# A change to a kernel

A Trainium2 kernel in raw Bass. Each change is traced through the code before it is run; then its result is given, and at the end why.

## The inputs

From the reference program:

~~~python
kernel_name = 'mk_macaron_d2_jaxref_r8_a78b52'
~~~

The reference program's inputs, by name, type and shape:

~~~text
L0_attn_x: float32 [16, 256, 128]
L0_attn_qkv_w: float32 [384, 128]
L0_attn_qkv_b: float32 [384]
L0_attn_out_w: float32 [128, 128]
L0_attn_out_b: float32 [128]
L0_ffn_wqkv: float32 [2, 128, 1536]
L0_ffn_q_scale: float32 [2, 64]
L0_ffn_k_scale: float32 [2, 64]
L0_ffn_wo: float32 [2, 512, 128]
L0_ffn_ln_g: float32 [2, 128]
L0_ffn_ln_b: float32 [2, 128]
L0_ffn_w1: float32 [2, 128, 682]
L0_ffn_b1: float32 [2, 682]
L0_ffn_w2: float32 [2, 341, 128]
L0_ffn_b2: float32 [2, 128]
L1_attn_qkv_weight: float32 [384, 128]
L1_attn_proj_weight: float32 [128, 128]
L1_attn_proj_bias: float32 [128]
L1_ffn_wr: float32 [128, 8]
L1_ffn_br: float32 [8]
L1_ffn_w1: float32 [8, 128, 512]
L1_ffn_b1: float32 [8, 512]
L1_ffn_w2: float32 [8, 512, 128]
L1_ffn_b2: float32 [8, 128]
~~~

## The kernel

This version passes the check below. Parts that the changes do not touch are left out, as marked.

~~~python
from contextlib import ExitStack
import numpy as np
# ... lines 3 to 8 stand in the diff
ACT = mybir.ActivationFunctionType
AX = mybir.AxisListType.X
SEQS, T, D = 16, 256, 128
LANES = 2
TURNS = SEQS // LANES
TILES = T // 128
P = 128
HEADS, DH, WIN = 8, 64, 64
INNER = HEADS * DH
# ... lines 18 to 24 left out
AH, ADH = 16, 8
SLOT = 32
O_TILE = (AH - 1) * (ADH + 1) + P
# ... lines 28 to 33 stand in the diff
MASKED = -1e30
LN_SET = "natural_log_exp_and_others"
LN_RATE = dict(x_in=1, mean_ready=1, centered=1, squared=1, var_ready=1, log_var=1, rstd=1, normed=1)
LAYER_RATE = dict(
    h_hi=2, h_lo=2, qk_ready=1, qk_sb=1, v_ready=1, v_sb=1, sq_sb=1, ss=1, ss_max=1, ln_ss=1, rnorm=1,
    t_cos=1, t_sin=1, t_sum=1, qk_rot=1, qkT_ready=1, qT_sb=1, kT_sb=1, q_bf=1, k_bf=1, s_ready=3, s_max=3,
# ... lines 40 to 49 left out
ATTN_RATE = LN_RATE | dict(
# ... lines 51 to 59 stand in the diff
PHASES = [("ffn", ffn_rates()), ("attn", ATTN_RATE), ("ffn", ffn_rates()),
          ("moe", MOE_RATE), ("lin", LIN_RATE), ("moe", MOE_RATE)]
def shape_constants():
# ... lines 63 to 80 left out
    eye = np.eye(P)
# ... lines 82 to 85 left out
    pos = np.arange(T)
    slopes = 0.5 ** np.arange(AH)
    qc, kc = np.zeros((P, T)), np.zeros((P, AH // 4, T))
    lo_q, lo_k = np.zeros((P, 1)), np.zeros((P, 1))
    sgn = np.where(pos < P, 1.0, -1.0)
    for s in range(4):
# ... lines 92 to 98 left out
        lo_q[r + 8:r + 16] = -1.0
# ... lines 100 to 109 stand in the diff
        at[k] = (n, n + v.shape[1])
        n += v.shape[1]
    return np.concatenate([v.astype(np.float32) for v in parts.values()], 1), at
def build(nc, io, at):
    ctx = ExitStack()
    with ctx:
        def sb(name, shape, dt=F32, on=ctx):
            return on.enter_context(nc.sbuf_tensor(name, shape, dt))
        def sem(name):
            return ctx.enter_context(nc.semaphore(name))
        lanes = range(LANES)
        R = [ctx.enter_context(nc.psum_tensor(f"psum{L}", [P, 4, 512], F32)) for L in lanes]
        X = sb("x_all", [P, SEQS, T])
        Xl = [sb(f"x{L}", [P, T]) for L in lanes]
        Y = [sb(f"y{L}", [P, T + 1]) for L in lanes]
        cen = [sb(f"centered{L}", [P, T]) for L in lanes]
# ... lines 126 to 128 left out
        work = [sb(f"work{L}", [P, 6144]) for L in lanes]
        A = [w[:, 0:2048] for w in work]
        B = [w[:, 2048:4096] for w in work]
        C = [w[:, 4096:6144] for w in work]
        sm = [sb(f"small{L}", [P, 256]) for L in lanes]
# ... lines 134 to 142 left out
        ones = sb("mean_weights", [P, P])
        one_col = sb("one_col", [P, 2])
        eps = sb("eps", [P, 1])
        half_ln = sb("half_ln", [P, 1])
        eye = sb("eye", [P, P])
# ... lines 148 to 155 left out
        slopeb = sb("slope_eye_bf", [P, AH, P], BF16)
# ... lines 157 to 163 stand in the diff
        lb_ = sb("lin_out_bias", [P, 1])
        lnb = sb("ln_b", [P, DEPTH])
        lng = sb("ln_g", [P, DEPTH])
# ... lines 167 to 175 stand in the diff
        aw_hi, aw_lo = sb("attn_w_hi", [P, AW], F32R), sb("attn_w_lo", [P, AW], F32R)
# ... lines 177 to 181 left out
        hh = [sb(f"h_hi{L}", [P, T], F32R) for L in lanes]
        hl = [sb(f"h_lo{L}", [P, T], F32R) for L in lanes]
        oh = [sb(f"o_hi{L}", [P, 4, T], F32R) for L in lanes]
        ol = [sb(f"o_lo{L}", [P, 4, T], F32R) for L in lanes]
        with ExitStack() as ffn_only:
# ... lines 187 to 189 left out
            Vw = [sb(f"v{L}", [P, TILES * HEADS * (DH + 1) + P], F32, ffn_only) for L in lanes]
# ... lines 191 to 211 stand in the diff
            base["x_out"] += 1
            rate = PHASES[ph][1]
            def value(name, k=1):
                return turn * rate[name] + (base[name] + k)
            return value
# ... lines 217 to 222 left out
            return C[L][:, (t % 4) * 512:(t % 4 + 1) * 512]
# ... lines 224 to 234 stand in the diff
            for q in range(4):
                sp.dma_start(xin[:, 8 * q:8 * q + 8, :], x_t[:, 8 * q:8 * q + 8, :]).then_inc(x_loaded, 16)
            sp.wait_ge(pads, 3)
            for l in range(DEPTH):
                sp.dma_start(raw_qkv[:, l, :], io["wqkv"][l]).then_inc(w_loaded, 16)
# ... lines 240 to 242 left out
                for g in range(2):
                    a = o2 - o1 + g * HC * P
                    sp.dma_start(r[:, a:a + HID], io["w1"][l][:, g * HID:(g + 1) * HID]).then_inc(w_loaded, 16)
                for c in range(HC):
                    n = min(P, HID - c * P)
                    a = o3 - o1 + c * P
                    sp.dma_start(r[0:n, a:a + P], io["w2"][l][c * P:c * P + n, :]).then_inc(w_loaded, 16)
# ... lines 250 to 259 stand in the diff
                sp.dma_start(out_t[:, 4 * q:4 * q + 4, :], xin[:, 4 * q:4 * q + 4, :]).then_inc(stored, 16)
            sp.wait_ge(stored, 16 * 8)
        def load_small(eng):
            n = 0
            def load(dst, src):
                nonlocal n
                n += 1
                eng.dma_start(dst, src, allow_slow_non_contiguous=True).then_inc(small_loaded, 16)
# ... lines 268 to 276 left out
            for l in range(DEPTH):
                for g in range(2):
                    for c in range(HC):
                        m = min(P, HID - c * P)
# ... lines 281 to 293 stand in the diff
# ... lines 294 to 297 left out
            pool.memset(ones[:, :], 1.0 / D).then_inc(ready, 1)
# ... lines 299 to 304 stand in the diff
            def ffn(ph):
                with pool.Fori(0, TURNS) as turn:
                    v = counter(ph, turn)
                    for l in range(DEPTH):
                        for L in lanes:
# ... lines 310 to 313 left out
                            for g in range(4):
                                for s in range(2):
                                    o_, i_ = slice(32 * s, 32 * s + 32), slice(32 - 32 * s, 64 - 32 * s)
                                    last = pool.tensor_tensor(
                                        b[:, g, :, o_], a[:, g, :, i_],
                                        t[:, g, o_].unsqueeze(1).to_broadcast([P, HEADS, 32]), ALU.mult)
# ... lines 320 to 325 stand in the diff
                act.wait_ge(S["centered"][L], v("centered", k))
                act.activation(sqr[L][:, :], cen[L][:, :], ACT.Square).then_inc(S["squared"][L], 1)
# ... lines 328 to 333 left out
            def layer_norm(v, k):
                for L in lanes:
                    ln_stages(v, k, L)
                for L in lanes:
                    ln_rstd(v, k, L)
# ... lines 339 to 388 left out
            def attn(ph):
                with act.Fori(0, TURNS) as turn:
# ... lines 391 to 398 left out
                    for t in range(AH):
                        for L in lanes:
# ... lines 401 to 403 left out
                            act.activation(APT(L, t), R[L][:, t % 3, :], ACT.Exp).then_inc(S["p_sb"][L], 1)
# ... lines 405 to 424 stand in the diff
                    act.preload_act_table_set(LN_SET)
                    layer_norm(v, 1)
                    for L in lanes:
                        act.wait_ge(S["qk_ready"][L], v("qk_ready", 1))
                        act.activation(A[L][:, 0:T], R[L][:, 0, 0:T], ACT.Relu).then_inc(S["qT_sb"][L], 1)
                        act.wait_ge(S["v_ready"][L], v("v_ready", 1))
                        act.activation(A[L][:, T:3 * T], R[L][:, 1, :], ACT.Relu).then_inc(S["v_sb"][L], 1)
            def load(dst, src):
                act.dma_start(dst, src, allow_slow_non_contiguous=True).then_inc(c_loaded, 16)
# ... lines 434 to 436 left out
            load(lo_q[:, :], const("lo_q"))
# ... lines 438 to 444 stand in the diff
# ... lines 445 to 447 left out
            act.wait_ge(ready, 6)
            act.wait_ge(xT_sb, 8)
# ... lines 450 to 458 stand in the diff
            def link(ins):
                steps[0] += 1
                ins.then_inc(chain, 1)
                dve.wait_ge(chain, steps[0])
            def split(hi, lo, src):
                link(dve.tensor_copy(hi, src))
                return dve.tensor_tensor(lo, src, hi.bitcast(F32), ALU.subtract)
# ... lines 466 to 480 left out
            for q in range(8):
# ... lines 482 to 488 stand in the diff
                link(dve.tensor_scalar(Tq[:, c, :], part("qc"), bq[:, c:c + 1], None, ALU.add))
# ... lines 490 to 509 left out
                dve.tensor_tensor(cen[L][:, :], src, R[L][:, 3, 0:T], ALU.subtract).then_inc(S["centered"][L], 1)
# ... lines 511 to 514 left out
                dve.tensor_tensor(cen[L][:, :], cen[L][:, :], rst[L][:, :], ALU.mult).then_inc(S["normed"][L], 1)
                dve.wait_ge(S["normed"][L], v("normed", k))
                dve.tensor_copy(hh[L][:, :], cen[L][:, :]).then_inc(S["h_hi"][L], 1)
# ... lines 518 to 538 left out
                            dve.tensor_copy(hh[L][:, :], Y[L][:, 0:T]).then_inc(S["h_hi"][L], 1)
# ... lines 540 to 558 left out
                            dve.tensor_tensor(C[L], C[L], B[L], ALU.add).then_inc(S["t_sum"][L], 1)
# ... lines 560 to 593 left out
                            dve.tensor_copy(mT[L][0:2 * HEADS, :], R[L][0:2 * HEADS, 2, 0:T]).then_inc(S["mT_sb"][L], 1)
# ... lines 595 to 627 left out
                            dve.tensor_copy(oh[L][:, 0:HC, :], U[L][:, :, :]).then_inc(S["u_hi"][L], 1)
# ... lines 629 to 645 left out
            def ln_front(ph, v, turn):
                x_in(v, turn)
                for L in lanes:
                    dve.wait_ge(S["x_in"][L], v("x_in"))
                    center(v, 1, L, Xl[L][:, :])
                for L in lanes:
                    normed_split(v, 1, 1, L)
            def attn(ph):
                with dve.Fori(0, TURNS) as turn:
# ... lines 655 to 711 left out
                    for L in lanes:
# ... lines 713 to 768 stand in the diff
                    ln_front(ph, v, turn)
                    for L in lanes:
                        dve.wait_ge(S["s_ready"][L], v("s_ready"))
                        dve.tensor_tensor(B[L][:, 0:P], R[L][:, 2, 0:P], block[:, :], ALU.mult).then_inc(S["m_hi"][L], 1)
# ... lines 773 to 788 left out
                    for L in lanes:
                        dve.wait_ge(S["proj_ready"][L], v("proj_ready"))
                        dve.scalar_tensor_tensor(out=X[:, turn * LANES + L, :], in0=R[L][:, 0, 0:T], scalar=lb_[:, 0:1],
                                                 in1=Xl[L][:, :], op0=ALU.add, op1=ALU.add).then_inc(S["x_out"][L], 1)
# ... lines 793 to 797 left out
# ... lines 798 to 810 stand in the diff
                    .then_inc(xo_sb, 1)
        @block_.tensor
        def _(pe):
            def three(out, w_hi, w_lo, x_hi, x_lo, first, last):
                pe.matmul(out, w_hi, x_hi, start=first, stop=False)
                pe.matmul(out, w_lo, x_hi, start=False, stop=False)
                return pe.matmul(out, w_hi, x_lo, start=False, stop=last)
            def mean(v, k, L, src):
# ... lines 819 to 823 left out
            def outer_norm(v):
                for L in lanes:
                    pe.wait_ge(S["x_in"][L], v("x_in"))
                    mean(v, 1, L, Xl[L][:, :])
                for L in lanes:
                    var(v, 1, L)
            pe.wait_ge(c_loaded, 16 * N_C)
            for q in range(8):
                if q % 2 == 0:
                    pe.wait_ge(x_loaded, 16 * 4)
                for n in range(4):
# ... lines 835 to 841 stand in the diff
# ... lines 842 to 971 left out
            def attn(ph):
                wq, wk, wv, wo = 0, 4 * P, 8 * P, 9 * P
                with pe.Fori(0, TURNS) as turn:
# ... lines 975 to 1046 left out
                    for L in lanes:
# ... lines 1048 to 1050 left out
                        last.then_inc(S["oT_ready"][L], 1)
                    for L in lanes:
                        pe.wait_ge(S["oT_lo"][L], v("oT_lo"))
# ... lines 1054 to 1106 stand in the diff
                    v = counter(ph, turn)
                    outer_norm(v)
                    for L in lanes:
                        pe.wait_ge(S["h_lo"][L], v("h_lo"))
                        three(R[L][:, 0, 0:T], lw_hi[:, wq:wq + P], lw_lo[:, wq:wq + P], hh[L][:, :], hl[L][:, :],
                              True, True).then_inc(S["qk_ready"][L], 1)
                        for t in range(TILES):
                            ts_, ws = slice(t * P, (t + 1) * P), slice(wkv, wkv + 2 * P)
# ... lines 1115 to 1134 left out
                              True, True).then_inc(S["proj_ready"][L], 1)
# ... lines 1136 to 1145 stand in the diff
                for n in range(4):
# ... lines 1147 to 1154 left out
    consts, at = shape_constants()
    w = f["L0_attn_qkv_w"].reshape(AH, 3, ADH, D)
    bias = f["L0_attn_qkv_b"].reshape(AH, 3, ADH)
# ... lines 1158 to 1164 left out
    lin_w = np.concatenate([f["L1_attn_qkv_weight"], f["L1_attn_proj_weight"]], 0).T
# ... lines 1166 to 1172 left out
        ew2=f["L1_ffn_w2"], eb2=f["L1_ffn_b2"])
    arrays = {k: np.ascontiguousarray(a) for k, a in arrays.items()}
    nc = bacc.Bacc("TRN2", target_bir_lowering=False, num_devices=1)
    io = {k: nc.dram_tensor(f"in_{k}", a.shape, F32, kind="ExternalInput").ap() for k, a in arrays.items()}
# ... lines 1177 to 1180 left out
~~~

## The check

Each version is built for the chip and then run in the instruction-level simulator with its race detector on. The run must end, and the outputs must be finite and agree with the reference within bounds. A version can fail by a data race, a semaphore race, a deadlock, NaN or inf, wrong values, a read of memory that it has not written, or a refusal by the build. The simulator fills memory that was never written with NaN and refuses most reads of bytes that still belong to an earlier tile.

## Change 1, to the kernel above

~~~diff
--- before.py
+++ after.py
@@ -3,6 +3,7 @@
 import concourse.bass as bass
 from concourse import mybir
 F32 = mybir.dt.float32
+I32 = mybir.dt.int32
 F32R = mybir.dt.float32r
 BF16 = mybir.dt.bfloat16
 ALU = mybir.AluOpType
@@ -28,6 +29,12 @@
 ROW_POS, ROW_ONE, ROW_MHI, ROW_MLO = 24, 25, 26, 27
 NE, EF = 8, 512
 EC = EF // P
+TT = SEQS * TILES
+BACK = 4
+ROWS = TT + NE - 1
+SLOTS = ROWS * P
+PAIRS = SEQS // 2
+EW = EF + EC * P + EC
 LH = 32
 LDH = D // LH
 EPS = 1e-5
@@ -51,9 +58,7 @@
     h_hi=1, h_lo=1, qk_ready=1, t_cos=2, qT_sb=2, qk_rot=2, v_ready=1, v_sb=1, s_ready=4, s_max=4, m_hi=1, m_lo=1,
     mT_ready=1, mT_sb=1, st_ready=AH, p_sb=AH, o_ready=AH, o_rec=1, o_sb=1, oT_ready=1, oT_hi=1, oT_lo=1,
     proj_ready=1, x_out=1)
-MOE_RATE = LN_RATE | dict(
-    h_hi=1, h_lo=1, qk_ready=1, ss=1, ss_max=1, t_cos=1, t_sin=1, t_sum=1, qk_rot=1, qkT_ready=1, mT_sb=1,
-    mT_ready=1, up_ready=NE, gelu_sb=NE, u_hi=NE, u_lo=NE, down_ready=NE, u_sb=NE + 1, oT_ready=1, x_out=1)
+MOE_RATE = dict(x_out=1)
 LIN_RATE = LN_RATE | dict(
     h_hi=1, h_lo=1, qk_ready=1, v_ready=1, qT_sb=1, v_sb=1, s_ready=1, m_hi=1, m_lo=1, o_ready=1,
     t_sum=1, o_rec=1, o_sb=1, oT_hi=1, oT_lo=1, proj_ready=1, x_out=1)
@@ -100,10 +105,12 @@
         lo_k[r + 16:r + 24] = -1.0
     slope_eye = np.concatenate([-2.0 * m * eye for m in slopes], 1)
     block = (p // LDH == f // LDH).astype(np.float32)
-    order = np.tile(np.arange(NE, 0, -1), (P, TILES))
+    order = np.tile(np.arange(NE, 0, -1), (P, TT))
+    before = (p < f).astype(np.float32)
+    row_no = np.tile(np.repeat(np.arange(ROWS), NE), (P, 1))
     parts = dict(rot=rot, masks=np.concatenate([st0, st1, s0, s1], 1), relu=np.concatenate([relu_pf, relu_fp], 1),
                  qc=qc, sel=sel.reshape(P, -1), slope_eye=slope_eye,
-                 eye=eye, kc=kc.reshape(P, -1), lo_q=lo_q, lo_k=lo_k, block=block, order=order,
+                 eye=eye, kc=kc.reshape(P, -1), lo_q=lo_q, lo_k=lo_k, block=block, order=order, before=before, row_no=row_no,
                  parity=np.stack([np.arange(P) < DH, np.arange(P) >= DH], 1))
     at, n = {}, 0
     for k, v in parts.items():
@@ -157,7 +164,6 @@
         lo_q, lo_k = sb("lo_q", [P, 1]), sb("lo_k", [P, 1])
         Tq, Tk = sb("q_rows", [P, 4, T]), sb("k_rows", [P, 4, T])
         block = sb("block", [P, P])
-        order = sb("order", [P, TILES, NE])
         bq, bk = sb("bias_q", [P, 4]), sb("bias_k", [P, 4])
         bv = sb("bias_v", [P, D])
         ab = sb("attn_out_bias", [P, 1])
@@ -167,9 +173,8 @@
         b1 = sb("b1", [P, DEPTH, 2 * HC])
         b2 = sb("b2", [P, DEPTH])
         wr = sb("router", [P, NE])
-        br = sb("router_bias", [P, TILES, NE])
-        eb1 = sb("expert_b1", [P, NE, EC])
-        eb2 = sb("expert_b2", [NE, D])
+        wr_eye = sb("router_eye", [P, NE + P])
+        br = sb("router_bias", [P, NE])
         AW = 4 * P * 2 + 2 * P
         LW = 4 * P
         FW = 3 * INNER + 4 * P + 2 * HC * P + HC * P
@@ -191,21 +196,58 @@
             V = [w[:, 0:TILES * HEADS * (DH + 1)].rearrange("p (t h d) -> p t h d", t=TILES, h=HEADS) for w in Vw]
             fw_hi = sb("ffn_w_hi", [P, DEPTH, FW], F32R, ffn_only)
             fw_lo = sb("ffn_w_lo", [P, DEPTH, FW], F32R, ffn_only)
-        ew_hi = sb("expert_w_hi", [P, 2, NE, EF], F32R)
-        ew_lo = sb("expert_w_lo", [P, 2, NE, EF], F32R)
+        ew = sb("expert_w", [P, NE, EW])
+        eb1 = sb("expert_b1", [P, NE, EC])
+        eb2 = sb("expert_b2", [P, NE, D])
+        order = sb("order", [P, TT, NE])
+        before = sb("rows_before", [P, P])
+        row_no = sb("row_no", [P, ROWS, NE])
+        beforeb = sb("rows_before_bf", [P, P], BF16)
+        onesb = sb("ones_bf", [P, P], BF16)
+        score = sb("scores", [P, TT, NE])
+        pick = sb("picked", [P, TT, NE])
+        pickb = sb("picked_bf", [P, TT, NE], BF16)
+        rt = [sb(f"route{n}", [P, TT, NE]) for n in range(3)]
+        top = sb("top", [P, TT])
+        posf = sb("position_f", [P, TT])
+        pos = sb("position", [P, TT], I32)
+        ecount = sb("expert_counts", [P, 8, NE])
+        eint = sb("expert_counts_int", [P, NE], I32)
+        row_ge = sb("row_ge", [P, ROWS, NE])
+        rowf = sb("row_expert_f", [P, ROWS])
+        rowe = sb("row_expert", [P, ROWS], I32)
+        hrows = work[1][:, 0:TT * D].rearrange("p (t d) -> p t d", d=D)
+        mh = [work[0][:, 1024 + 512 * n:1536 + 512 * n] for n in range(2)]
+        mq = [work[0][:, 2048 + 512 * n:2560 + 512 * n] for n in range(2)]
+        wbuf = [work[0][:, 3072 + EW * n:3072 + EW * (n + 1)] for n in range(2)]
+        xtile = [sb(f"tile_x{n}", [P, D]) for n in range(4)]
+        xT = [sb(f"tile_xT{n}", [P, P]) for n in range(2)]
+        gT = [sb(f"tile_g{n}", [P, EC, P]) for n in range(2)]
+        yrow = [sb(f"tile_y{n}", [P, D]) for n in range(2)]
         lw_hi, lw_lo = sb("lin_w_hi", [P, LW], F32R), sb("lin_w_lo", [P, LW], F32R)
         o1, o2, o3 = 3 * INNER, 3 * INNER + 4 * P, 3 * INNER + 4 * P + 2 * HC * P
         xin = work[0][:, 0:4096].rearrange("p (n d) -> p n d", d=D)
         raw_qkv = work[1][:, 0:2 * o1].rearrange("p (l n) -> p l n", l=2)
         raw_rest = [work[0][:, 4096:4096 + FW - o1], work[1][:, 2 * o1:2 * o1 + FW - o1]]
-        raw_lin = work[0][:, NE * EF:NE * EF + LW]
+        raw_lin = work[0][:, 0:LW]
         part = lambda name: stage[:, at[name][0]:at[name][1]]
-        raw_e = [work[L][:, 0:NE * EF].rearrange("p (e f) -> p e f", e=NE) for L in lanes]
+        Wb = [ew[:, :, 0:EF], ew[:, :, EF:EF + EC * P], ew[:, :, EF + EC * P:EW]]
+        bank = lambda n: R[n // 4][:, n % 4, :]
         S = {name: [sem(f"{name}{L}") for L in lanes] for name in sorted(set().union(*[r for _, r in PHASES]))}
         x_loaded, w_loaded, small_loaded, c_loaded = sem("x_loaded"), sem("w_loaded"), sem("small_loaded"), sem("c_loaded")
         pads, ready, xT_ready, xT_sb = sem("pads"), sem("ready"), sem("xT_ready"), sem("xT_sb")
         lbw, fold, chain = sem("lbw"), sem("fold"), sem("chain")
-        ew_loaded, ew_split = sem("ew_loaded"), sem("ew_split")
+        lw_loaded, lw_split, ew_loaded = sem("lw_loaded"), sem("lw_split"), sem("ew_loaded")
+        m_mean, m_cen, m_sq, m_var, m_log, m_rstd, m_h = [sem(f"moe_{n}") for n in
+            ("mean", "centered", "squared", "var", "log", "rstd", "normed")]
+        m_routed, m_score, m_rows, m_pick, m_rank, m_pos = [sem(f"moe_{n}") for n in
+            ("routed", "score", "rows", "pick", "rank", "pos")]
+        m_scattered, m_xt, m_xT, m_w, m_up, m_g = [sem(f"moe_{n}") for n in
+            ("scattered", "tile_t", "tile_T", "tile_w", "up", "gelu")]
+        m_down, m_y, m_yT = [sem(f"moe_{n}") for n in ("down", "y", "y_T")]
+        m_xin = [sem(f"moe_tile_in{n}") for n in range(4)]
+        m_yout = [sem(f"moe_y_out{n}") for n in range(2)]
+        m_back = [sem(f"moe_back{n}") for n in range(BACK)]
         xo_ready, xo_sb, stored = sem("xo_ready"), sem("xo_sb"), sem("stored")
         def counter(ph, turn):
             base = {n: sum(r.get(n, 0) for _, r in PHASES[:ph]) * TURNS for n in S}
@@ -224,11 +266,14 @@
         def AV(L):
             return Vw[L][:, 0:TILES * AH * (ADH + 1)]\
                 .rearrange("p (t h d) -> p t h d", t=TILES, h=AH)
-        def EG(L):
-            return A[L][:, 0:EC * T].rearrange("p (c t) -> p c t", c=EC)
+        def const(name):
+            return io["consts"][:, at[name][0]:at[name][1]]
         block_ = ctx.enter_context(nc.Block())
-        N_C = 8 + 12
-        N_SMALL = 26
+        N_C = 7 + 12
+        N_SMALL = 23
+        N_ZERO = 2
+        h_sorted = nc.dram_tensor("h_sorted", (SLOTS, D), F32).ap()
+        y_sorted = nc.dram_tensor("y_sorted", (SLOTS, D), F32).ap()
         @block_.sync
         def _(sp):
             x_t = io["x"].rearrange("b (n p) d -> p (b n) d", p=P)
@@ -250,10 +295,35 @@
             for L in lanes:
                 v = counter(3, 0)
                 sp.wait_ge(S["x_out"][L], v("x_out", 0))
-            sp.dma_start(raw_e[0], io["ew1"].rearrange("e h f -> h e f")).then_inc(ew_loaded, 16)
-            sp.dma_start(raw_e[1].rearrange("p e (c n) -> p e c n", c=EC),
-                         io["ew2"].rearrange("e (c p) n -> p e c n", p=P)).then_inc(ew_loaded, 16)
-            sp.dma_start(raw_lin, io["lin_w"]).then_inc(ew_loaded, 16)
+            sp.dma_start(raw_lin, io["lin_w"]).then_inc(lw_loaded, 16)
+            sp.dma_start(order[:, :, :].rearrange("p t e -> p (t e)"), const("order")).then_inc(lw_loaded, 16)
+            sp.dma_start(before[:, :], const("before")).then_inc(lw_loaded, 16)
+            sp.dma_start(row_no[:, :, :].rearrange("p r e -> p (r e)"), const("row_no")).then_inc(lw_loaded, 16)
+            sp.dma_start(Wb[0], io["ew1"].rearrange("e h f -> h e f")).then_inc(ew_loaded, 16)
+            for e in range(NE):
+                sp.dma_start(Wb[1][:, e, :].rearrange("p (c n) -> p c n", c=EC),
+                             io["ew2"][e].rearrange("(c p) n -> p c n", p=P)).then_inc(ew_loaded, 16)
+            sp.dma_start(eb1[:, :, :], io["eb1"].rearrange("e (c p) -> p e c", p=P), allow_slow_non_contiguous=True)                .then_inc(ew_loaded, 16)
+            sp.dma_start(eb2[:, :, :].rearrange("p e d -> p (e d)"),
+                         io["eb2"].rearrange("e d -> (e d)").partition_broadcast(P)).then_inc(ew_loaded, 16)
+            def moe(n):
+                for j in range(ROWS):
+                    i = n * ROWS + j
+                    if j == 0:
+                        sp.wait_ge(m_scattered, 16 * TT * (n + 1))
+                    if i >= 4:
+                        sp.wait_ge(m_xt, i - 3)
+                    sp.dma_start(xtile[i % 4][:, :], h_sorted[j * P:(j + 1) * P, :]).then_inc(m_xin[i % 4], 16)
+                    if j >= 3:
+                        sp.wait_ge(m_y, i - 2)
+                        sp.dma_start(y_sorted[(j - 3) * P:(j - 2) * P, :], yrow[(i - 3) % 2][:, :])\
+                            .then_inc(m_yout[(i - 3) % 2], 16)
+                for j in range(ROWS - 3, ROWS):
+                    i = n * ROWS + j
+                    sp.wait_ge(m_y, i + 1)
+                    sp.dma_start(y_sorted[j * P:(j + 1) * P, :], yrow[i % 2][:, :]).then_inc(m_yout[i % 2], 16)
+            moe(0)
+            moe(1)
             out_t = io["out"].rearrange("b (n p) d -> p (b n) d", p=P)
             for q in range(8):
                 sp.wait_ge(xo_sb, q + 1)
@@ -281,13 +351,8 @@
                         load(b1[0:m, l, g * HC + c:g * HC + c + 1],
                              io["b1"][l, g * HID + c * P:g * HID + c * P + m].rearrange("(p a) -> p a", a=1))
             load(wr[:, :], io["wr"])
-            load(br[:, 0, :], io["br"].partition_broadcast(P))
-            load(br[:, 1, :], io["br"].partition_broadcast(P))
-            load(eb1[:, :, :], io["eb1"].rearrange("e (c p) -> p e c", p=P))
-            load(eb2[:, :], io["eb2"])
+            load(br[:, :], io["br"].partition_broadcast(P))
             assert n == N_SMALL, n
-        def const(name):
-            return io["consts"][:, at[name][0]:at[name][1]]
         @block_.gpsimd
         def _(pool):
             for l in range(DEPTH):
@@ -299,6 +364,11 @@
             pool.memset(one_col[:, :], 1.0).then_inc(ready, 1)
             pool.memset(eps[:, :], EPS).then_inc(ready, 1)
             pool.memset(half_ln[:, :], float(8.0 * np.log(2.0))).then_inc(ready, 1)
+            pool.wait_ge(ready, 4)
+            some = lambda n: ones[:, :].unsqueeze(1).to_broadcast([P, n, D])
+            pool.dma_start(h_sorted[0:TT * P, :].rearrange("(t p) d -> p t d", p=P), some(TT)).then_inc(small_loaded, 16)
+            pool.dma_start(h_sorted[TT * P:SLOTS, :].rearrange("(t p) d -> p t d", p=P), some(NE - 1))\
+                .then_inc(small_loaded, 16)
             for L in lanes:
                 pool.memset(Y[L][:, :], 0.0).then_inc(S["x_out"][L], 1)
                 pool.memset(Vw[L][:, :], 1.0).then_inc(ready, 1)
@@ -320,6 +390,21 @@
                             last.then_inc(S["t_sin"][L], 1)
             ffn(0)
             ffn(2)
+            def moe(n):
+                pool.wait_ge(m_rows, PAIRS * (n + 1))
+                pool.wait_ge(m_pos, n + 1)
+                for t in range(TT):
+                    pool.indirect_dma_start(out=h_sorted, out_offset=bass.IndirectOffsetOnAxis(ap=pos[:, t:t + 1], axis=0),
+                                            in_=hrows[:, t, :], in_offset=None).then_inc(m_scattered, 16)
+                pool.wait_ge(m_scattered, 16 * TT * (n + 1))
+                for q in range(2):
+                    pool.wait_ge(m_yout[q], 16 * len(range(q, ROWS * (n + 1), 2)))
+                for t in range(TT):
+                    pool.indirect_dma_start(out=hrows[:, t, :], out_offset=None, in_=y_sorted,
+                                            in_offset=bass.IndirectOffsetOnAxis(ap=pos[:, t:t + 1], axis=0))\
+                        .then_inc(m_back[t // (TT // BACK)], 16)
+            moe(0)
+            moe(1)
         @block_.scalar
         def _(act):
             def ln_stages(v, k, L, src_free=None):
@@ -405,20 +490,36 @@
                     for L in lanes:
                         act.wait_ge(S["oT_ready"][L], v("oT_ready", 1))
                         act.activation(hh[L][:, :], R[L][:, 0, 0:T], ACT.Copy).then_inc(S["oT_hi"][L], 1)
-            def moe(ph):
-                with act.Fori(0, TURNS) as turn:
-                    v = counter(ph, turn)
-                    act.preload_act_table_set(LN_SET)
-                    layer_norm(v, 1)
-                    for e in range(NE):
-                        for L in lanes:
-                            act.wait_ge(S["up_ready"][L], v("up_ready", e + 1))
-                            if e:
-                                act.wait_ge(S["u_lo"][L], v("u_lo", e))
-                            for c in range(EC):
-                                last = act.activation(EG(L)[:, c, :], R[L][:, c // 2, (c % 2) * T:(c % 2 + 1) * T],
-                                                      ACT.Gelu, bias=eb1[:, e, c:c + 1])
-                            last.then_inc(S["gelu_sb"][L], 1)
+            def moe(n):
+                act.preload_act_table_set(LN_SET)
+                for k in range(PAIRS + 1):
+                    if k < PAIRS:
+                        i = n * PAIRS + k
+                        act.wait_ge(m_cen, i + 1)
+                        act.activation(mq[i % 2][:, :], mh[i % 2][:, :], ACT.Square).then_inc(m_sq, 1)
+                    if k >= 1:
+                        i = n * PAIRS + k - 1
+                        act.wait_ge(m_routed, i + 1)
+                        for b in range(2):
+                            last = act.activation(hrows[:, 4 * (k - 1) + 2 * b:4 * (k - 1) + 2 * b + 2, :],
+                                                  bank(4 + 2 * (i % 2) + b)[:, 0:2 * (NE + P)]
+                                                  .rearrange("p (t d) -> p t d", t=2)[:, :, NE:NE + P], ACT.Copy)
+                        last.then_inc(m_rows, 1)
+                    if k < PAIRS:
+                        i = n * PAIRS + k
+                        act.wait_ge(m_var, i + 1)
+                        act.activation(mq[i % 2][:, :], bank(2 + i % 2), ACT.Ln, bias=eps[:, 0:1]).then_inc(m_log, 1)
+                        act.wait_ge(m_log, i + 1)
+                        act.activation(mq[i % 2][:, :], mq[i % 2][:, :], ACT.Exp, scale=-0.5).then_inc(m_rstd, 1)
+                for j in range(ROWS):
+                    i = n * ROWS + j
+                    act.wait_ge(m_up, i + 1)
+                    if i >= 2:
+                        act.wait_ge(m_down, i - 1)
+                    for c in range(EC):
+                        last = act.activation(gT[i % 2][:, c, :], bank(2 + i % 2)[:, c * P:(c + 1) * P], ACT.Gelu,
+                                              bias=wbuf[i % 2][:, EF + EC * P + c:EF + EC * P + c + 1])
+                    last.then_inc(m_g, 1)
             def lin(ph):
                 with act.Fori(0, TURNS) as turn:
                     v = counter(ph, turn)
@@ -438,7 +539,6 @@
             load(lo_k[:, :], const("lo_k"))
             load(block[:, :], const("block"))
             load(parity[:, :], const("parity"))
-            load(order[:, :, :].rearrange("p t e -> p (t e)"), const("order"))
             for l in range(DEPTH):
                 for g, name in enumerate(("q_scale", "k_scale")):
                     load(scl[:, l, g, 0, :], io[name][l].partition_broadcast(P))
@@ -450,9 +550,9 @@
             ffn(0)
             attn(1)
             ffn(2)
-            moe(3)
+            moe(0)
             lin(4)
-            moe(5)
+            moe(1)
         @block_.vector
         def _(dve):
             steps = [0]
@@ -482,7 +582,9 @@
                 dve.wait_ge(xT_ready, q + 1)
                 dve.tensor_copy(X[:, 2 * q:2 * q + 2, :].rearrange("p s t -> p (s t)"), R[q // 4][:, q % 4, :])\
                     .then_inc(xT_sb, 1)
-            dve.wait_ge(small_loaded, 16 * N_SMALL)
+            dve.wait_ge(small_loaded, 16 * (N_SMALL + N_ZERO))
+            link(dve.tensor_copy(wr_eye[:, 0:NE], wr[:, :]))
+            link(dve.tensor_copy(wr_eye[:, NE:NE + P], eye[:, :]))
             link(split(aw_hi[:, :], aw_lo[:, :], raw_small[:, :]))
             link(dve.tensor_scalar(bq[:, :], bq[:, :], float(ADH) ** -0.5, None, ALU.mult))
             for c in range(4):
@@ -713,56 +815,101 @@
                         dve.wait_ge(S["proj_ready"][L], v("proj_ready"))
                         dve.scalar_tensor_tensor(out=X[:, turn * LANES + L, :], in0=R[L][:, 1, 0:T], scalar=ab[:, 0:1],
                                                  in1=Xl[L][:, :], op0=ALU.add, op1=ALU.add).then_inc(S["x_out"][L], 1)
-            def moe(ph):
-                with dve.Fori(0, TURNS) as turn:
-                    v = counter(ph, turn)
-                    ln_front(ph, v, turn)
-                    for L in lanes:
-                        s3 = lambda a: sm[L][:, a:a + TILES * NE].rearrange("p (t e) -> p t e", t=TILES)
-                        bc = lambda a: sm[L][:, a:a + TILES].unsqueeze(2).to_broadcast([P, TILES, NE])
-                        dve.wait_ge(S["qk_ready"][L], v("qk_ready"))
-                        dve.tensor_tensor(s3(0), R[L][:, 3, 0:TILES * NE].rearrange("p (t e) -> p t e", t=TILES),
-                                          br[:, :, :], ALU.add).then_inc(S["ss"][L], 1)
-                        dve.wait_ge(S["ss"][L], v("ss"))
-                        dve.tensor_reduce(sm[L][:, 16:18], s3(0), AX, ALU.max).then_inc(S["ss_max"][L], 1)
-                        dve.wait_ge(S["ss_max"][L], v("ss_max"))
-                        dve.tensor_tensor(s3(32), s3(0), bc(16), ALU.is_ge).then_inc(S["t_cos"][L], 1)
-                        dve.wait_ge(S["t_cos"][L], v("t_cos"))
-                        dve.tensor_tensor(s3(48), s3(32), order[:, :, :], ALU.mult).then_inc(S["t_sin"][L], 1)
-                        dve.wait_ge(S["t_sin"][L], v("t_sin"))
-                        dve.tensor_reduce(sm[L][:, 18:20], s3(48), AX, ALU.max).then_inc(S["t_sum"][L], 1)
-                        dve.wait_ge(S["t_sum"][L], v("t_sum"))
-                        dve.tensor_tensor(s3(64), s3(48), bc(18), ALU.is_ge).then_inc(S["qk_rot"][L], 1)
-                    for L in lanes:
-                        dve.wait_ge(S["qkT_ready"][L], v("qkT_ready"))
-                        dve.tensor_copy(B[L][0:NE, 0:T], R[L][0:NE, 3, T:2 * T]).then_inc(S["mT_sb"][L], 1)
-                    for L in lanes:
-                        dve.wait_ge(S["mT_ready"][L], v("mT_ready"))
-                        dve.tensor_copy(B[L][:, T:2 * T], R[L][:, 3, 0:T]).then_inc(S["u_sb"][L], 1)
-                    for e in range(NE):
-                        for L in lanes:
-                            dve.wait_ge(S["gelu_sb"][L], v("gelu_sb", e + 1))
-                            if e:
-                                dve.wait_ge(S["down_ready"][L], v("down_ready", e))
-                            dve.tensor_copy(oh[L][:, :, :], EG(L)).then_inc(S["u_hi"][L], 1)
-                            dve.wait_ge(S["u_hi"][L], v("u_hi", e + 1))
-                            dve.tensor_tensor(ol[L][:, :, :], EG(L), oh[L][:, :, :].bitcast(F32), ALU.subtract)\
-                                .then_inc(S["u_lo"][L], 1)
-                        for L in lanes:
-                            dve.wait_ge(S["down_ready"][L], v("down_ready", e + 1))
-                            dve.wait_ge(S["u_sb"][L], v("u_sb", e + 1))
-                            for t in range(TILES):
-                                acc = B[L][:, T + t * P:T + (t + 1) * P]
-                                last = dve.scalar_tensor_tensor(
-                                    out=acc, in0=R[L][:, 2, t * P:(t + 1) * P],
-                                    scalar=sm[L][:, 64 + t * NE + e:65 + t * NE + e], in1=acc,
-                                    op0=ALU.mult, op1=ALU.add)
-                            last.then_inc(S["u_sb"][L], 1)
-                    for L in lanes:
-                        dve.wait_ge(S["oT_ready"][L], v("oT_ready"))
-                        dve.scalar_tensor_tensor(out=X[:, turn * LANES + L, :], in0=R[L][:, 3, 0:T], scalar=0.5,
-                                                 in1=Xl[L][:, :], op0=ALU.mult, op1=ALU.add)\
-                            .then_inc(S["x_out"][L], 1)
+            def moe(n):
+                for L in lanes:
+                    v = counter(3 + 2 * n, 0)
+                    dve.wait_ge(S["x_out"][L], v("x_out", 0))
+                for k in range(PAIRS + 2):
+                    if k < PAIRS:
+                        i = n * PAIRS + k
+                        dve.wait_ge(m_mean, i + 1)
+                        if i >= 2:
+                            dve.wait_ge(m_routed, i - 1)
+                        dve.tensor_tensor(mh[i % 2][:, :], X[:, 2 * k:2 * k + 2, :].rearrange("p s t -> p (s t)"),
+                                          bank(i % 2), ALU.subtract).then_inc(m_cen, 1)
+                    if 1 <= k <= PAIRS:
+                        i = n * PAIRS + k - 1
+                        dve.wait_ge(m_rstd, i + 1)
+                        dve.tensor_tensor(mh[i % 2][:, :], mh[i % 2][:, :], mq[i % 2][:, :], ALU.mult).then_inc(m_h, 1)
+                    if k >= 2:
+                        i = n * PAIRS + k - 2
+                        dve.wait_ge(m_rows, i + 1)
+                        for b in range(2):
+                            t0 = 4 * (k - 2) + 2 * b
+                            last = dve.tensor_tensor(score[:, t0:t0 + 2, :],
+                                                     bank(4 + 2 * (i % 2) + b)[:, 0:2 * (NE + P)]
+                                                     .rearrange("p (t d) -> p t d", t=2)[:, :, 0:NE],
+                                                     br[:, :].unsqueeze(1).to_broadcast([P, 2, NE]), ALU.add)
+                        last.then_inc(m_score, 1)
+                dve.wait_ge(m_score, PAIRS * (n + 1))
+                every = lambda a: a.unsqueeze(2).to_broadcast([P, TT, NE])
+                link(dve.tensor_reduce(top[:, :], score[:, :, :], AX, ALU.max))
+                link(dve.tensor_tensor(pick[:, :, :], score[:, :, :], every(top[:, :]), ALU.is_ge))
+                link(dve.tensor_tensor(score[:, :, :], pick[:, :, :], order[:, :, :], ALU.mult))
+                link(dve.tensor_reduce(top[:, :], score[:, :, :], AX, ALU.max))
+                link(dve.tensor_tensor(pick[:, :, :], score[:, :, :], every(top[:, :]), ALU.is_ge))
+                dve.tensor_copy(pickb[:, :, :], pick[:, :, :]).then_inc(m_pick, 1)
+                dve.wait_ge(m_rank, n + 1)
+                by_e = lambda a: a.rearrange("p (t e) -> p e t", e=NE)
+                count = rt[0][:, :, :].rearrange("p t e -> p (t e)").rearrange("p (e t) -> p e t", e=NE)
+                upto = rt[1][:, :, :].rearrange("p t e -> p (t e)").rearrange("p (e t) -> p e t", e=NE)
+                flat = lambda a: a[:, :, :].rearrange("p t e -> p (t e)")
+                link(dve.tensor_copy(count, by_e(bank(1)[:, 0:TT * NE])))
+                link(dve.tensor_tensor_scan(flat(rt[1]), flat(rt[0]), flat(rt[0]), 0.0, ALU.add, ALU.bypass))
+                link(dve.tensor_tensor(flat(rt[0]), flat(rt[1]), flat(rt[0]), ALU.subtract))
+                end, begin, num, pad, pend, pbeg, shift, _ = [ecount[:, q, :] for q in range(8)]
+                link(dve.memset(ecount[:, :, :], 0.0))
+                link(dve.tensor_copy(end, upto[:, :, TT - 1]))
+                link(dve.tensor_copy(begin[:, 1:NE], end[:, 0:NE - 1]))
+                link(dve.tensor_tensor(num, end, begin, ALU.subtract))
+                link(dve.tensor_scalar(eint[:, :], num, float(P - 1), None, ALU.add))
+                link(dve.tensor_scalar(eint[:, :], eint[:, :], 7, None, ALU.arith_shift_right))
+                link(dve.tensor_copy(pad, eint[:, :]))
+                link(dve.tensor_tensor_scan(pend, pad, pad, 0.0, ALU.add, ALU.bypass))
+                link(dve.tensor_tensor(pbeg, pend, pad, ALU.subtract))
+                link(dve.scalar_tensor_tensor(out=shift, in0=pbeg, scalar=float(P), in1=begin, op0=ALU.mult,
+                                              op1=ALU.subtract))
+                link(dve.tensor_tensor(count, count, shift.unsqueeze(2).to_broadcast([P, NE, TT]), ALU.add))
+                by_t = flat(rt[0]).rearrange("p (e t) -> p t e", e=NE)
+                link(dve.tensor_tensor(rt[2][:, :, :], bank(0)[:, 0:TT * NE].rearrange("p (t e) -> p t e", e=NE), by_t,
+                                       ALU.add))
+                link(dve.tensor_tensor(rt[2][:, :, :], rt[2][:, :, :], pick[:, :, :], ALU.mult))
+                link(dve.tensor_reduce(posf[:, :], rt[2][:, :, :], AX, ALU.add))
+                dve.tensor_copy(pos[:, :], posf[:, :]).then_inc(m_pos, 1)
+                over = row_ge[:, :, :]
+                link(dve.tensor_tensor(over, row_no[:, :, :], pend.unsqueeze(1).to_broadcast([P, ROWS, NE]), ALU.is_ge))
+                link(dve.tensor_reduce(rowf[:, :], over, AX, ALU.add))
+                link(dve.tensor_scalar(rowe[:, :], rowf[:, :], float(NE - 1), None, ALU.min))
+                def weights(j):
+                    i = n * ROWS + j
+                    if i >= 2:
+                        dve.wait_ge(m_down, i - 1)
+                    e = dve.value_load(rowe[0:1, j:j + 1], min_val=0, max_val=NE - 1)
+                    dve.tensor_copy(wbuf[i % 2][:, :], ew[:, bass.ds(e, 1), :].rearrange("p a n -> p (a n)"))\
+                        .then_inc(m_w, 1)
+                    return e
+                chosen = {0: weights(0)}
+                for k in range(ROWS + 1):
+                    if k < ROWS:
+                        i = n * ROWS + k
+                        dve.wait_ge(m_xt, i + 1)
+                        if i >= 2:
+                            dve.wait_ge(m_up, i - 1)
+                        dve.tensor_copy(xT[i % 2][:, :], bank(i % 2)[:, 0:P]).then_inc(m_xT, 1)
+                    if k >= 1:
+                        i = n * ROWS + k - 1
+                        dve.wait_ge(m_down, i + 1)
+                        if i >= 2:
+                            dve.wait_ge(m_yout[i % 2], 16 * (i // 2))
+                        dve.tensor_tensor(yrow[i % 2][:, :], bank(4 + i % 2)[:, 0:P],
+                                          eb2[:, bass.ds(chosen[k - 1], 1), :].rearrange("p a d -> p (a d)"), ALU.add)\
+                            .then_inc(m_y, 1)
+                    if k + 1 < ROWS:
+                        chosen[k + 1] = weights(k + 1)
+                for s in range(SEQS):
+                    dve.wait_ge(m_yT, n * SEQS + s + 1)
+                    dve.scalar_tensor_tensor(out=X[:, s, :], in0=bank(s % 4)[:, 0:T], scalar=0.5, in1=X[:, s, :],
+                                             op0=ALU.mult, op1=ALU.add).then_inc(S["x_out"][s % LANES], 1)
             def lin(ph):
                 with dve.Fori(0, TURNS) as turn:
                     v = counter(ph, turn)
@@ -798,13 +945,15 @@
             for L in lanes:
                 link(dve.memset(Vw[L][:, :], 1.0))
             ffn(2)
-            dve.wait_ge(ew_loaded, 48)
-            for w in range(2):
-                link(split(ew_hi[:, w], ew_lo[:, w], raw_e[w]))
-            split(lw_hi[:, :], lw_lo[:, :], raw_lin).then_inc(ew_split, 1)
-            moe(3)
+            dve.wait_ge(lw_loaded, 64)
+            link(dve.tensor_copy(beforeb[:, :], before[:, :]))
+            link(dve.memset(onesb[:, :], 1.0))
+            dve.wait_ge(ew_loaded, 16 * (NE + 3))
+            link(dve.tensor_copy(Wb[2], eb1[:, :, :]))
+            split(lw_hi[:, :], lw_lo[:, :], raw_lin).then_inc(lw_split, 1)
+            moe(0)
             lin(4)
-            moe(5)
+            moe(1)
             for q in range(8):
                 dve.wait_ge(xo_ready, q + 1)
                 dve.tensor_copy(xin[:, 4 * q:4 * q + 4, :].rearrange("p n d -> p (n d)"), R[q // 4][:, q % 4, :])\
@@ -835,7 +984,7 @@
                     last = pe.transpose(R[q // 4][:, q % 4, n * P:(n + 1) * P], xin[:, 4 * q + n, :], eye[:, :])
                 last.then_inc(xT_ready, 1)
             pe.wait_ge(w_loaded, 16 * 7 * DEPTH)
-            pe.wait_ge(small_loaded, 16 * N_SMALL)
+            pe.wait_ge(small_loaded, 16 * (N_SMALL + N_ZERO))
             pe.wait_ge(xT_sb, 8)
             for l in range(DEPTH):
                 for c in range(2 * HC):
@@ -1054,53 +1203,72 @@
                         ws = slice(wo, wo + P)
                         three(R[L][:, 1, 0:T], aw_hi[:, ws], aw_lo[:, ws], hh[L][:, :], hl[L][:, :], True, True)\
                             .then_inc(S["proj_ready"][L], 1)
-            def moe(ph):
-                with pe.Fori(0, TURNS) as turn:
-                    v = counter(ph, turn)
-                    outer_norm(v)
-                    for L in lanes:
-                        pe.wait_ge(S["h_lo"][L], v("h_lo"))
-                        for t in range(TILES):
-                            last = pe.matmul(R[L][:, 3, t * NE:(t + 1) * NE], cen[L][:, t * P:(t + 1) * P], wr[:, :],
-                                             start=True, stop=True)
-                        last.then_inc(S["qk_ready"][L], 1)
-                    for L in lanes:
-                        pe.wait_ge(S["qk_rot"][L], v("qk_rot"))
-                        for t in range(TILES):
-                            a = 64 + t * NE
-                            last = pe.transpose(R[L][0:NE, 3, T + t * P:T + (t + 1) * P], sm[L][:, a:a + NE], eye[:, :])
-                        last.then_inc(S["qkT_ready"][L], 1)
-                    for L in lanes:
-                        pe.wait_ge(S["mT_sb"][L], v("mT_sb"))
-                        for t in range(TILES):
-                            last = pe.matmul(R[L][:, 3, t * P:(t + 1) * P], B[L][0:NE, t * P:(t + 1) * P], eb2[:, :],
-                                             start=True, stop=True)
-                        last.then_inc(S["mT_ready"][L], 1)
-                    for e in range(NE + 1):
-                        for L in lanes:
-                            if e < NE:
-                                if e:
-                                    pe.wait_ge(S["gelu_sb"][L], v("gelu_sb", e))
-                                for c in range(EC):
-                                    ws = slice(c * P, (c + 1) * P)
-                                    last = three(R[L][:, c // 2, (c % 2) * T:(c % 2 + 1) * T], ew_hi[:, 0, e, ws],
-                                                 ew_lo[:, 0, e, ws], hh[L][:, :], hl[L][:, :], True, True)
-                                last.then_inc(S["up_ready"][L], 1)
-                        for L in lanes:
-                            if e:
-                                pe.wait_ge(S["u_lo"][L], v("u_lo", e))
-                                pe.wait_ge(S["u_sb"][L], v("u_sb", e))
-                                for t in range(TILES):
-                                    for c in range(EC):
-                                        ws, ts_ = slice(c * P, (c + 1) * P), slice(t * P, (t + 1) * P)
-                                        last = three(R[L][:, 2, ts_], oh[L][:, c, ts_], ol[L][:, c, ts_],
-                                                     ew_hi[:, 1, e - 1, ws], ew_lo[:, 1, e - 1, ws], c == 0, c == EC - 1)
-                                last.then_inc(S["down_ready"][L], 1)
-                    for L in lanes:
-                        pe.wait_ge(S["u_sb"][L], v("u_sb", NE + 1))
-                        for t in range(TILES):
-                            last = pe.transpose(R[L][:, 3, t * P:(t + 1) * P], B[L][:, T + t * P:T + (t + 1) * P], eye[:, :])
-                        last.then_inc(S["oT_ready"][L], 1)
+            def moe(n):
+                for L in lanes:
+                    v = counter(3 + 2 * n, 0)
+                    pe.wait_ge(S["x_out"][L], v("x_out", 0))
+                for k in range(PAIRS + 2):
+                    if k < PAIRS:
+                        i = n * PAIRS + k
+                        if i >= 2:
+                            pe.wait_ge(m_cen, i - 1)
+                        pe.matmul(bank(i % 2), ones[:, :], X[:, 2 * k:2 * k + 2, :].rearrange("p s t -> p (s t)"),
+                                  start=True, stop=True).then_inc(m_mean, 1)
+                    if 1 <= k <= PAIRS:
+                        i = n * PAIRS + k - 1
+                        pe.wait_ge(m_sq, i + 1)
+                        if i >= 2:
+                            pe.wait_ge(m_log, i - 1)
+                        pe.matmul(bank(2 + i % 2), ones[:, :], mq[i % 2][:, :], start=True, stop=True).then_inc(m_var, 1)
+                    if k >= 2:
+                        i = n * PAIRS + k - 2
+                        pe.wait_ge(m_h, i + 1)
+                        if i >= 2:
+                            pe.wait_ge(m_score, i - 1)
+                        for t in range(4):
+                            o = (t % 2) * (NE + P)
+                            last = pe.matmul(bank(4 + 2 * (i % 2) + t // 2)[:, o:o + NE + P],
+                                             mh[i % 2][:, t * P:(t + 1) * P], wr_eye[:, :], start=True, stop=True)
+                        last.then_inc(m_routed, 1)
+                pe.wait_ge(m_pick, n + 1)
+                pk = pickb[:, :, :].rearrange("p t e -> p (t e)")
+                pe.matmul(bank(0)[:, 0:TT * NE], beforeb[:, :], pk, start=True, stop=True)
+                pe.matmul(bank(1)[:, 0:TT * NE], onesb[:, :], pk, start=True, stop=True).then_inc(m_rank, 1)
+                pe.wait_ge(m_pos, n + 1)
+                for k in range(ROWS + 2):
+                    if k < ROWS:
+                        i = n * ROWS + k
+                        pe.wait_ge(m_xin[i % 4], 16 * (i // 4 + 1))
+                        if i >= 2:
+                            pe.wait_ge(m_xT, i - 1)
+                        pe.transpose(bank(i % 2)[:, 0:P], xtile[i % 4][:, :], eye[:, :]).then_inc(m_xt, 1)
+                    if k >= 2:
+                        i = n * ROWS + k - 2
+                        pe.wait_ge(m_g, i + 1)
+                        if i >= 2:
+                            pe.wait_ge(m_y, i - 1)
+                        for c in range(EC):
+                            last = pe.matmul(bank(4 + i % 2)[:, 0:P], gT[i % 2][:, c, :],
+                                             wbuf[i % 2][:, EF + c * P:EF + (c + 1) * P], start=c == 0, stop=c == EC - 1)
+                        last.then_inc(m_down, 1)
+                    if 1 <= k <= ROWS:
+                        i = n * ROWS + k - 1
+                        pe.wait_ge(m_xT, i + 1)
+                        pe.wait_ge(m_w, i + 1)
+                        if i >= 2:
+                            pe.wait_ge(m_g, i - 1)
+                        for c in range(EC):
+                            last = pe.matmul(bank(2 + i % 2)[:, c * P:(c + 1) * P], wbuf[i % 2][:, c * P:(c + 1) * P],
+                                             xT[i % 2][:, :], start=True, stop=True)
+                        last.then_inc(m_up, 1)
+                for s in range(SEQS):
+                    i = n * SEQS + s
+                    pe.wait_ge(m_back[s * BACK // SEQS], 16 * (n + 1) * (TT // BACK))
+                    if s >= 4:
+                        pe.wait_ge(S["x_out"][s % LANES], counter(3 + 2 * n, (s - 4) // LANES)("x_out", 1))
+                    for t in range(TILES):
+                        last = pe.transpose(bank(s % 4)[:, t * P:(t + 1) * P], hrows[:, TILES * s + t, :], eye[:, :])
+                    last.then_inc(m_yT, 1)
             def lin(ph):
                 wq, wkv, wp = 0, P, 3 * P
                 with pe.Fori(0, TURNS) as turn:
@@ -1136,10 +1304,10 @@
             ffn(0)
             attn(1)
             ffn(2)
-            pe.wait_ge(ew_split, 1)
-            moe(3)
+            pe.wait_ge(lw_split, 1)
+            moe(0)
             lin(4)
-            moe(5)
+            moe(1)
             for L in lanes:
                 pe.wait_ge(S["x_out"][L], counter(len(PHASES) - 1, TURNS)("x_out", 0))
             for q in range(8):
~~~

### Trace

1. Hunks, in order.
- I32, TT=32, BACK=4, ROWS=32+8-1=39, SLOTS=4992, PAIRS=8 and EW=512+512+4=1028 appear. MOE_RATE shrinks to `x_out`.
- Constants: `order` widens to 256 columns; `before` [128,128] and `row_no` [128,312] are new.
- SBUF: `order`, `eb1`, `eb2` move to after the ffn_only block; `wr_eye` is added and `br` loses a dimension. ew_hi/ew_lo give way to `ew`, routing buffers and tile rings. hrows, mh, mq and wbuf are views of work.
- Semaphores m_*, lw_*, ew_loaded; DRAM `h_sorted`, `y_sorted`; N_C 19, N_SMALL 23, N_ZERO 2.
- SP loads weights late and streams tiles; Pool prefills, scatters and gathers; ACT, DVE and PE get a new moe(n) without Fori.

2. Load counts. ACT drops its `order` load, so N_C goes 8+12 to 7+12. load_small drops one `br` load, eb1 and eb2: 26-3=23. The two prefills add 32 to small_loaded, and both printed waits become `16 * (N_SMALL + N_ZERO)`=400. lw_loaded has four DMAs (64). ew_loaded has 1+8+1+1=11, and `16 * (NE + 3)` is 176. Every wait is on a full total.

3. Space. Old ew_hi+ew_lo: 2·(2·8·512·4)=65536 bytes. New: ew 32896, eb2 4096, gT 4096, rt 3072, xtile 2048, row_no and row_ge 2496, order, score and pick 3072, xT and yrow 2048, the rest near 2.8 KiB; about 56 KiB. The region shrinks. Outside it, wr_eye's 544 bytes replace more than 700.

4. Does the late memory still have ffn readers? These buffers follow the closed ffn_only stack, so they can alias Vw and fw. SP loads only after `sp.wait_ge(S["x_out"][L], v("x_out", 0))` with counter(3,0), meaning all ffn(2) outputs. DVE's beforeb and onesb come after lw_loaded 64. raw_lin is work[0] 0:512; mh is 1024:2048, mq 2048:3072, wbuf 3072:5128, inside 6144. hrows is work[1] 0:4096. No overlap among them.

5. x_out under the new rate. MOE_RATE gives 1·8 per lane; the final loop increments `S["x_out"][s % LANES]` for 16 sequences, 8 per lane. For s=4 the PE waits counter(3,0)("x_out",1), which is sequence 0's increment; s=15 waits turn 5 on lane 1, sequence 11. lin's bases drop the removed names on every engine through the same table.

6. Front pipeline: can it lock? k=0: PE mean 0, DVE cen 0, ACT Square 0, then ACT waits m_var 1. PE iteration 1 does mean 1 and var 0 (m_sq 1), so ACT does Ln and Exp. DVE iteration 1 does cen 1 and then normed 0. k=2: DVE cen 2 waits m_routed 1; PE iteration 2 gives it after mean 2 (m_cen 1), var 1 (m_sq 2) and m_h 1, all available. ACT iteration 2 rows wait m_routed 2, PE iteration 3, which needs m_sq 3, already incremented at the head of ACT iteration 2. Last: PE k=9 routes pair 7, ACT k=8 copies it, DVE k=9 scores it. No cycle.

7. Buffer reuse there. Square i overwrites mq[i%2], last read by normed i-2. Its m_cen i+1 follows m_routed i-1, which follows m_h i-1, so that read is over. Banks 0/1 means wait m_cen; banks 2/3 wait m_log; banks 4 to 7 wait m_score, and DVE scores wait m_rows, so ACT and DVE never read one bank together. Two start=True groups at columns 0 and 136 share a bank; each is one matmul, and the Trainium skill (PSUM page) says `first_mm` clears bits, not data. 272 columns fit 512.

8. Routing arithmetic. lhsT `before` is p<f, so bank 0 holds the count of earlier tokens; bank 1 holds tile totals on every partition. Counts in bf16 operands with fp32 accumulation are exact. The e-major scan less itself is exclusive; shift=128·pbeg-begin turns it into the padded start plus earlier tiles. With num=130: (130+127)>>7=2 rows. Sum of ceilings is at most 32+7=39, so pos<4992. row_no>=pend counts the finished experts, capped at 7. The scan with bypass as second op must return the sum; the Trainium skill does not say otherwise.

9. Operand legality. `cen` takes X in SBUF and one PSUM bank; score, rt[2], yrow and the final X update each take one PSUM tensor. Pool touches only SBUF and DRAM. Each DVE read of a result goes through link or a semaphore. rowe is linked before `value_load`.

10. Tile loop by hand. DVE: weights(0); k=0 copies xT 0, then weights(1). PE k=1: transpose 1, up 0. DVE k=1: xT 1, then y 0 waits m_down 1. PE k=2: transpose 2 waits m_xT 1; down 0 waits m_g 1, available; so y 0 proceeds and weights(2) waits m_down 1. Middle, k=20: xT 20 waits m_up 19; y 19 waits m_down 20 from PE iteration 21, which first transposes 21 with m_xT 20 satisfied. SP at j=21 needs m_xt 18 and, before that, m_y 18 at j=20; DVE's y 17 is done. Last: SP drains j=36 to 38, and DVE k=39 writes y 38 after PE k=40. It runs out cleanly.

11. DMA counts. Load i uses m_xin[i%4] only after tile i-4 was transposed, so one is in flight per semaphore; the wait is 16·(i//4+1). At i=39: slot 3, predecessors 3..35 are nine loads, wait 160 is the tenth. yrow i=39 waits m_yout[1]≥16·19, and odd tiles 1..37 are nineteen. Pool waits 20·16 and 19·16 for n=0. Scatter waits 512 and then 1024; the m_back groups hold eight gathers each and are waited in full.

12. DRAM order. Could padded slots be read unwritten? Both prefills cover 4096+896=4992 rows, and DVE's small_loaded wait precedes m_pos, on which Pool waits before scattering. `pool.wait_ge(ready, 4)` precedes the broadcast of `ones`. Gathers wait for all y stores and for scatter completion, so hrows may be overwritten. In n=1 the new scatter follows the second m_pos, after all earlier loads and gathers. Destinations are distinct by step 8.

13. Weights. wbuf tail bytes 1024:1028 come from `tensor_copy(Wb[2], eb1)`; ACT's bias read follows m_up, hence m_w. weights(i) waits m_down i-1, so tile i-2 has finished up, gelu and down.

14. Tail and reuse. m_back[s//4] covers tiles 8q..8q+7, sequences 4q..4q+3. Banks 0..3 are free: transposes and gelu ended before y was stored. Output is 0.5·y+X as before, fp32 throughout.

15. Weighing. No fault was found on the printed lines. The residual doubts are builder handling of the scan's bypass, dynamic slices by value_load, and indirect DMA tracking. The riskiest new access is the sorted-row load, closed by `sp.wait_ge(m_scattered, 16 * TT * (n + 1))` together with the prefill counted in small_loaded. The forecast is a pass.

Verdict before the run: it passes the check (chance of passing: 72 in 100).

### Result

The version passed the check. It also gave the right result on a Trainium2 chip.

## Why change 1 passed

A near version failed with a semaphore race:

~~~text
SemaphoreRace: PE (I-8254) waits for semaphore $232 moe_tile_in >= 16, which can be met by SP (I-89) (incremented it to 16) and also by SP (I-92) (incremented it to 64): on hardware the wait may pass after either.
~~~

From that version to this one (the hunks that bear on the fault; 4 others are left out):

~~~diff
--- before.py
+++ after.py
@@ -242,7 +243,10 @@
         m_routed, m_score, m_rows, m_pick, m_rank, m_pos = [sem(f"moe_{n}") for n in
             ("routed", "score", "rows", "pick", "rank", "pos")]
-        m_scattered, m_xin, m_xt, m_xT, m_w, m_up, m_g = [sem(f"moe_{n}") for n in
-            ("scattered", "tile_in", "tile_t", "tile_T", "tile_w", "up", "gelu")]
-        m_down, m_y, m_yout, m_back, m_yT = [sem(f"moe_{n}") for n in ("down", "y", "y_out", "back", "y_T")]
+        m_scattered, m_xt, m_xT, m_w, m_up, m_g = [sem(f"moe_{n}") for n in
+            ("scattered", "tile_t", "tile_T", "tile_w", "up", "gelu")]
+        m_down, m_y, m_yT = [sem(f"moe_{n}") for n in ("down", "y", "y_T")]
+        m_xin = [sem(f"moe_tile_in{n}") for n in range(4)]
+        m_yout = [sem(f"moe_y_out{n}") for n in range(2)]
+        m_back = [sem(f"moe_back{n}") for n in range(BACK)]
         xo_ready, xo_sb, stored = sem("xo_ready"), sem("xo_sb"), sem("stored")
         def counter(ph, turn):
@@ -310,12 +314,13 @@
                     if i >= 4:
                         sp.wait_ge(m_xt, i - 3)
-                    sp.dma_start(xtile[i % 4][:, :], h_sorted[j * P:(j + 1) * P, :]).then_inc(m_xin, 16)
+                    sp.dma_start(xtile[i % 4][:, :], h_sorted[j * P:(j + 1) * P, :]).then_inc(m_xin[i % 4], 16)
                     if j >= 3:
                         sp.wait_ge(m_y, i - 2)
-                        sp.dma_start(y_sorted[(j - 3) * P:(j - 2) * P, :], yrow[(i - 3) % 2][:, :]).then_inc(m_yout, 16)
+                        sp.dma_start(y_sorted[(j - 3) * P:(j - 2) * P, :], yrow[(i - 3) % 2][:, :])\
+                            .then_inc(m_yout[(i - 3) % 2], 16)
                 for j in range(ROWS - 3, ROWS):
                     i = n * ROWS + j
                     sp.wait_ge(m_y, i + 1)
-                    sp.dma_start(y_sorted[j * P:(j + 1) * P, :], yrow[i % 2][:, :]).then_inc(m_yout, 16)
+                    sp.dma_start(y_sorted[j * P:(j + 1) * P, :], yrow[i % 2][:, :]).then_inc(m_yout[i % 2], 16)
             moe(0)
             moe(1)
@@ -1233,5 +1239,5 @@
                     if k < ROWS:
                         i = n * ROWS + k
-                        pe.wait_ge(m_xin, 16 * (i + 1))
+                        pe.wait_ge(m_xin[i % 4], 16 * (i // 4 + 1))
                         if i >= 2:
                             pe.wait_ge(m_xT, i - 1)
~~~

The place most easily broken is the ring of tile loads. SP starts up to four loads ahead, and PE must know that its own tile has landed.

The near version counted all of them on one `m_xin`, with PE at `pe.wait_ge(m_xin, 16 * (i + 1))`. The first four loads have no `m_xt` wait, so all four can be in flight. The message says PE's wait for 16 can be met by I-89, which brings the count to 16, and by I-92, which brings it to 64; likely the first and fourth loads.

The Trainium skill's DMA page gives the rule: a transfer's engines finish independently, so a later transfer's early increments can fill a count before the earlier one has landed. It asks for one semaphore per in-flight slot. Message and page agree.

The passing version increments `m_xin[i % 4]` and waits `16 * (i // 4 + 1)`. SP reuses a slot only after `sp.wait_ge(m_xt, i - 3)`, when tile i-4 has been transposed. For i=39, slot 3 has nine earlier loads (3 to 35) and the wait is 160. Only one load per semaphore is open, so each wait has one meaning. Stale tiles from the near version on a chip: not run.

The trace in hindsight. The forecast was right. Step 11 decided it: "one is in flight per semaphore", tied to the transpose of tile i-4, with 160 for i=39 recounted correctly. The other sums checked also hold: 23 small loads, 176 for the weights, 4992 rows, 20 and 19 stores.

Two details slip. In step 13, 1024:1028 of `wbuf` are fp32 columns, not bytes. In step 3 the remaining buffers sum to 2648 bytes, nearer 2.6 KiB than 2.8, and the region still shrinks. Step 15 named the prefilled sorted rows as riskiest; the near run shows the load's completion count was the sharper risk, which step 11 had closed.

Step 8 assumed what the scan with bypass returns, and step 15 left dynamic slices and indirect transfers open. The simulator pass shows that all of them build and give the right values there, and the chip result agrees on its run.

To carry over. When a change streams tiles through a ring of DMA buffers and waits for each tile's load separately, check that each in-flight slot has its own completion semaphore, and that the slot's next load is issued only after its previous load was waited for or is otherwise known to have completed.
